# A change to a kernel

A Trainium2 kernel in Tile. Each change is traced through the code before it is run; then its result is given, and at the end why.

## The inputs

From the reference program:

~~~python
kernel_name = 'mk_xattn_ffn_d4_seqx_r8_9a5f14'
~~~

The reference program's inputs, by name, type and shape:

~~~text
x: float32 [32, 64, 256]
ctx_2048: float32 [32, 64, 256]
L0_xattn_gamma: float32 []
L0_ffn_gate_w: float32 [704, 256]
L0_ffn_up_w: float32 [704, 256]
L0_ffn_down_w: float32 [256, 704]
L0_ffn_gate_s: float32 [704]
L0_ffn_up_s: float32 [704]
L0_ffn_down_s: float32 [256]
L1_xattn_Wq: float32 [256, 256]
L1_xattn_bq: float32 [256]
L1_xattn_Wkv: float32 [256, 512]
L1_xattn_bkv: float32 [512]
L1_xattn_Wp: float32 [256, 256]
L1_xattn_bp: float32 [256]
L1_ffn_wq: float32 [256, 2048]
L1_ffn_bq: float32 [2048]
L1_ffn_wk: float32 [256, 2048]
L1_ffn_bk: float32 [2048]
L1_ffn_wv: float32 [256, 2048]
L1_ffn_bv: float32 [2048]
L1_ffn_wo: float32 [2048, 256]
L1_ffn_bo: float32 [256]
L1_ffn_ln1_w: float32 [256]
L1_ffn_ln1_b: float32 [256]
L1_ffn_ln2_w: float32 [256]
L1_ffn_ln2_b: float32 [256]
L1_ffn_w_gate: float32 [256, 4]
L1_ffn_we1: float32 [4, 256, 256]
L1_ffn_be1: float32 [4, 256]
L1_ffn_we2: float32 [4, 256, 256]
L1_ffn_be2: float32 [4, 256]
L2_xattn_w_in: float32 [192, 64]
L2_xattn_b_in: float32 [192]
L2_xattn_w_out: float32 [64, 64]
L2_xattn_b_out: float32 [64]
L2_xattn_w_ct: float32 [64, 64]
L2_xattn_b_ct: float32 [64]
L2_ffn_w1: float32 [1024, 256]
L2_ffn_g1: float32 [256]
L2_ffn_w2: float32 [1024, 256]
L2_ffn_g2: float32 [256]
L2_ffn_w3: float32 [256, 1024]
L2_ffn_g3: float32 [1024]
L3_ffn_gate_w: float32 [8, 256]
L3_ffn_w_gate: float32 [8, 256, 176]
L3_ffn_w_up: float32 [8, 256, 176]
L3_ffn_w_down: float32 [8, 176, 256]
L3_ffn_sw_gate: float32 [256, 352]
L3_ffn_sw_up: float32 [256, 352]
L3_ffn_sw_down: float32 [352, 256]
~~~

## The kernel

This version passes the check below. Parts that the changes do not touch are left out, as marked.

~~~python
from contextlib import ExitStack
import numpy as np
import concourse.bass as bass
import concourse.tile as tile
from concourse import mybir
from concourse._compat import with_exitstack
F32 = mybir.dt.float32
BF = mybir.dt.bfloat16
I16 = mybir.dt.int16
AF = mybir.ActivationFunctionType
ALU = mybir.AluOpType
AX = mybir.AxisListType
PSUM = bass.MemoryType.PSUM
P = 128
T = 2048
D = 256
NT = T // P
NG = 4
RND = 1.5 * 2.0**23
NEG = -1.0e30
# ... lines 21 to 24 left out
def tile_net(ctx: ExitStack, tc: tile.TileContext, a: dict, out: bass.AP):
    nc = tc.nc
    V, S, G, PE = nc.vector, nc.scalar, nc.gpsimd, nc.tensor
# ... lines 28 to 32 left out
    identb = const.tile([P, P], BF, name="identb")
    V.tensor_copy(identb, ident)
    rev = const.tile([P, 8], F32, name="rev")
    nc.sync.dma_start(rev, a["c_rev"])
    ones = const.tile([P, P], F32, name="ones")
    G.memset(ones, 1.0)
    mhalf = const.tile([P, 8], F32, name="mhalf")
    G.memset(mhalf, -0.5)
    xs = [const.tile([P, D], F32, name=f"x{i}") for i in range(NT)]
    cs = [const.tile([P, D], F32, name=f"c{i}") for i in range(NT)]
    def fetch(i):
        nc.sync.dma_start(xs[i], a["x"][i * P : (i + 1) * P, :])
        nc.sync.dma_start(cs[i], a["ctx_2048"][i * P : (i + 1) * P, :])
    AHEAD = 5
    for i in range(AHEAD if STAGES[0] == "A" else NT):
        fetch(i)
    beside = []
    pending = []
    def side_of(stage):
        return ("left", "right")[STAGES.index(stage) % 2]
    between = []
    shared = {}
    def ln_stats(pool, srcs, nm=""):
        n = len(srcs)
        mv = pool.tile([P, n, 2], F32, name=f"mv{nm}")
        for j, src in enumerate(srcs):
            st = pool.tile([P, 6], F32, name="bnst")
            V.bn_stats(st, src)
            V.bn_aggr(mv[:, j, :], st)
        ve = pool.tile([P, n], F32, name="ve")
        V.tensor_scalar(ve, mv[:, :, 1], 1e-5, None, ALU.add)
        rstd = pool.tile([P, n], F32, name=f"rstd{nm}")
        G.tensor_tensor(rstd, ve, mhalf[:, :n], ALU.pow)
        return mv, rstd
    def ln_apply(dst, src, mv, rstd, j):
        V.tensor_scalar(dst, src, mv[:, j, 0:1], rstd[:, j : j + 1], ALU.subtract, ALU.mult)
    def transpose_to(psum, src, tag, name):
        tp = psum.tile([P, 2, P], F32, tag=tag, name=name)
        for c in range(2):
            PE.transpose(tp[:, c, :], src[:, c * P : (c + 1) * P], ident)
        return tp
    def bcast_row(pool, src, n, name):
        t = pool.tile([P, n], F32, name=name)
        nc.sync.dma_start(t, src.partition_broadcast(P) if len(src.shape) == 1 else src.to_broadcast([P, n]))
        return t
    def load(pool, shape, src, name, eng=None):
        t = pool.tile(shape, F32, name=name)
        (eng or nc.sync).dma_start(t, src)
        return t
    def top2(pool, p, n, e):
        masks, vals, cur = [], [], p
        for k in range(2):
            m = pool.tile([P, n], F32, name=f"t2m{k}")
            V.tensor_reduce(m, cur, AX.X, ALU.max)
            key = pool.tile([P, n, e], F32, name=f"t2k{k}")
            V.tensor_tensor(key, cur, bc(m, 2, [P, n, e]), ALU.is_equal)
            V.tensor_tensor(key, key, bc(rev[:, :e], 1, [P, n, e]), ALU.mult)
            km = pool.tile([P, n], F32, name=f"t2km{k}")
            V.tensor_reduce(km, key, AX.X, ALU.max)
            s = pool.tile([P, n, e], F32, name=f"t2s{k}")
            V.tensor_tensor(s, key, bc(km, 2, [P, n, e]), ALU.is_equal)
            masks.append(s)
            vals.append(m)
            if k == 0:
                cur = pool.tile([P, n, e], F32, name="t2p")
                V.scalar_tensor_tensor(cur, s, -4.0, p, ALU.mult, ALU.add)
        return masks, vals
    def softmax_small(pool, logits, n, e):
        m = pool.tile([P, n], F32, name="smm")
        V.tensor_reduce(m, logits, AX.X, ALU.max)
        d = pool.tile([P, n, e], F32, name="smd")
        V.tensor_tensor(d, logits, bc(m, 2, [P, n, e]), ALU.subtract)
        S.activation(d, d, AF.Exp)
        s = pool.tile([P, n], F32, name="sms")
        V.tensor_reduce(s, d, AX.X, ALU.add)
        V.reciprocal(s, s)
        p = pool.tile([P, n, e], F32, name="smp")
        V.tensor_tensor(p, d, bc(s, 2, [P, n, e]), ALU.mult)
        return p
    def operand_buffers(pool, k, b):
        pair = {}
# ... lines 114 to 119 stand in the diff
        k["shift"], k["mask"] = [], []
        for r in range(2):
            sh = pool.tile([P, 4, 32], F32, name=f"shift{r}")
# ... lines 123 to 139 stand in the diff
            for lc in range(2):
                for q in range(4):
# ... lines 142 to 150 stand in the diff
            k["mask"].append(m)
        yield
    def values_of(vmo, lc):
        return vmo[:, lc].rearrange("p c (q z) -> p c q z", z=40)[:, :, :, 0:8]
    def stacked(pool, k, dram, src, kind, i):
        t3 = pool.tile([P, 3, D], BF, name=f"t3{kind}")
        r = pool.tile([P, D], F32, name=f"tr{kind}")
        G.tensor_copy(t3[:, 0, :], src)
        G.tensor_tensor(r, src, t3[:, 0, :], ALU.subtract)
        yield
        G.tensor_copy(t3[:, 1, :], r)
        G.tensor_tensor(t3[:, 2, :], r, t3[:, 1, :], ALU.subtract)
        d3 = dram.tile([P, 3, D], BF, name=f"d3{kind}")
        nc.sync.dma_start(d3, t3)
        return d3
    def stack_rows(k, d3, kind, i):
        st = k["st"][i % 4][kind]
        for a_ in range(3):
            for b_ in range(3):
                t = a_ if kind == "q" else b_
                m = 24 * a_ + 8 * b_
                nc.sync.dma_start(st[m : m + 8], d3[:, t, :].rearrange("(h d) c -> d h c", d=8))
    def stacks(pool, k, dram, q, kk, i):
        dq = yield from stacked(pool, k, dram, q, "q", i)
        yield
        dk = yield from stacked(pool, k, dram, kk, "k", i)
        stack_rows(k, dq, "q", i)
        yield
        stack_rows(k, dk, "k", i)
# ... lines 180 to 186 stand in the diff
            lo, hi = qr[qc]
            for hp in range(8):
                sc = psum.tile([P, 2, D], F32, tag="s1", name=f"s1_{i}_{qc}_{hp}", bufs=2)
                if band is not None:
                    PE.matmul(
                        sc[:, :, lo:hi], identb, band[:, qc, :, lo:hi], start=True, stop=False, skip_group_check=True,
# ... lines 193 to 199 stand in the diff
                yield
        tp = psum.tile([P, 2, P], F32, tag="tp", name=f"nmT_{i}")
# ... lines 202 to 226 stand in the diff
        S.activation(e[:, :, lo:hi], sc[:, :, lo:hi], AF.Exp, scale=scale)
        if band is not None:
            if lc == 0:
                parts = [((0, 64), 64, 1, -1), ((64, 192), 64 - 64, -1, 1)]
            else:
                parts = [((64, 192), 64 - 128 + 64, 1, -1), ((192, 256), 64 + 128 - 192, -1, 1)]
            for (s0, s1), base, step, chan in parts:
                G.affine_select(
                    e[:, :, s0:s1], e[:, :, s0:s1], [[0, 4], [step, s1 - s0]], ALU.is_ge, 0.0,
                    base=base, channel_multiplier=chan,
                )
        yield e
    def product_unit(o, vmo, e, band, u):
        q, lc = divmod(u, 2)
        lo, hi = banded(band)[lc]
        for c in range(4):
            PE.matmul(
                o[32 * c : 32 * c + 32, q // 2, lo:hi], vmo[:, lc, c, 32 * q : 32 * q + 32], e[:, c, lo:hi],
                start=u == 0, stop=q % 2 == 1 and lc == 1, skip_group_check=True,
            )
    def normalised(pool, psum, k, oc, i):
        den = psum.tile([P, D], F32, tag="tp", name=f"den_{i}")
        for r in range(2):
            PE.matmul(den, k["shift"][r], oc[:, r, :], start=r == 0, stop=r == 1)
        yield
        rd = pool.tile([P, D], F32, name="rd")
        for c in range(2):
            V.reciprocal(rd[:, c * P : (c + 1) * P], den[:, c * P : (c + 1) * P])
            yield
        num = pool.tile([P, D], F32, name="num")
        V.tensor_scalar(num, oc[:, 0, :], k["mask"][0], None, ALU.mult)
        V.scalar_tensor_tensor(num, oc[:, 1, :], k["mask"][1], num, ALU.mult, ALU.add)
        yield
# ... lines 260 to 266 stand in the diff
        def operands(i):
            return k["st"][i % 4]["q"], k["st"][i % 4]["k"]
        with tc.manual_schedule():
            for t in range(8 * early - 2, 8 * NT + 47):
                def tile_at(offset):
                    i, r = divmod(t - offset, 8)
                    return i if r == 0 and 0 <= i < NT else None
                def within(offset):
                    i, r = divmod(t - offset, 8)
                    return (i, r) if 0 <= i < NT else None
                prod, att, mx = within(30), within(28), within(16)
                if start is not None:
                    start(t)
                if (i := tile_at(38)) is not None:
                    oc = pool.tile([P, 2, D], F32, name="oc")
                    S.copy(oc, o.pop(i))
                    gens["f", i] = finish(i, oc)
# ... lines 284 to 304 stand in the diff
                        advance(gens.get((kind, i)))
                if att:
                    es[att] = next(unit)
                if prod:
                    i, u = prod
                    if u == 0:
                        o[i] = psum.tile([P, 2, D], F32, tag="o", name=f"o_{i}", bufs=1)
# ... lines 312 to 319 stand in the diff
    def run_A(w, side):
        with ExitStack() as es:
            cp = es.enter_context(tc.tile_pool(name="Ac", bufs=1, side=side))
            pool = es.enter_context(tc.tile_pool(name="Aw", bufs=2, side=side))
            dram = es.enter_context(tc.tile_pool(name="Ad", bufs=4, space=bass.MemoryType.DRAM))
            psum = es.enter_context(tc.tile_pool(name="Ap", bufs=1, space=PSUM))
            k = {}
            parts = attention_constants(cp, k)
            def prepare(i):
                if i < 4:
                    operand_buffers(cp, k, i)
                if i + AHEAD < NT:
                    fetch(i + AHEAD)
                if i == 3:
                    pending.pop()()
                ln = ln_stats(pool, [xs[i]])
                yield
                q = pool.tile([P, D], F32, name="q")
                ln_apply(q, xs[i], *ln, 0)
                yield
                yield
                yield
                yield from stacks(pool, k, dram, q, cs[i], i)
            def start(t):
                if t in (10, 12):
                    next(parts)
            def values(i):
                tp = transpose_to(psum, cs[i], "tp", f"cT_{i}")
                yield
                for lc in range(2):
                    V.tensor_copy(
                        values_of(k["vmo"][i % 2], lc), tp[:, lc, :].rearrange("p (c q d) -> p c q d", c=4, q=4)
                    )
                yield
            def finish(i, oc):
                rd = yield from normalised(pool, psum, k, oc, i)
                V.scalar_tensor_tensor(xs[i], rd, w["gamma"], xs[i], ALU.mult, ALU.add)
                yield
            attention_slots(pool, psum, k, None, SCALE8, prepare, values, finish, start)
    def load_B(wp):
        w = {}
        for nm in ("gate", "up"):
            w[nm] = load(wp, [P, 2, 704], a[f"L0_ffn_{nm}_w"].rearrange("(c p) n -> p c n", p=P), f"w{nm}")
            w[nm + "_s"] = load(wp, [P, 6], a[f"L0_ffn_{nm}_s"], f"s{nm}")
        dn = wp.tile([P, 6, D], F32, name="wdown")
        nc.sync.dma_start(dn[:, 0:5, :], a["L0_ffn_down_w"][0:640, :].rearrange("(c p) n -> p c n", p=P))
        nc.sync.dma_start(dn[0:64, 5, :], a["L0_ffn_down_w"][640:704, :])
        w["down"] = dn
        w["down_s"] = bcast_row(wp, a["L0_ffn_down_s"], D, "sdown")
        return w
    def run_B(w, side):
        with tc.tile_pool(name="Bw", bufs=2, side=side) as pool, tc.tile_pool(
            name="Bp", bufs=1, space=PSUM
        ) as psum:
            other, stats = beside.pop() if beside else (iter(()), iter(()))
            next(other, None)
            for g in range(NG):
                ids = range(4 * g, 4 * g + 4)
                xnT = norm_T(pool, psum, ids)
                hT = pool.tile([P, 6, 512], F32, name="hT")
                for ic in range(6):
                    m = P if ic < 5 else 64
                    gp = psum.tile([P, 512], F32, name="gp", bufs=2)
                    up = psum.tile([P, 512], F32, name="up", bufs=2)
                    for t, nm in ((gp, "gate"), (up, "up")):
                        for c in range(2):
                            PE.matmul(
                                t[:m], w[nm][:, c, ic * P : ic * P + m], xnT[:, c, :], start=c == 0, stop=c == 1
                            )
                    sg = pool.tile([P, 512], F32, name="sg")
                    S.activation(sg[:m], gp[:m], AF.Silu, scale=w["gate_s"][:m, ic : ic + 1])
                    V.scalar_tensor_tensor(
                        hT[:m, ic, :], up[:m], w["up_s"][:m, ic : ic + 1], sg[:m], ALU.mult, ALU.mult
                    )
                    next(other, None)
                for j, i in enumerate(ids):
                    op = psum.tile([P, D], F32, name="op")
                    for ic in range(6):
                        m = P if ic < 5 else 64
                        PE.matmul(
# ... lines 400 to 407 left out
    def norm_T(pool, psum, ids, src=None, wb=None, keep=None):
        src = xs if src is None else src
        mv, rstd = ln_stats(pool, [src[i] for i in ids])
        xnT = pool.tile([P, 2, 512], F32, name="xnT")
        for j, i in enumerate(ids):
            xn = pool.tile([P, D], F32, name="xn")
            ln_apply(xn, src[i], mv, rstd, j)
            if keep is not None:
# ... lines 416 to 418 left out
            if wb is None:
                S.copy(dst, tp)
            else:
                for c in range(2):
                    S.activation(
                        dst[:, c, :], tp[:, c, :], AF.Identity, bias=wb[1][:, c : c + 1], scale=wb[0][:, c : c + 1]
                    )
        return xnT
    def load_C(wp):
# ... lines 428 to 439 left out
        beside.append((keys_and_values(w), w["stats"]))
        return w
    def keys_and_values(w):
# ... lines 443 to 447 left out
        w["kT"] = kT = qkp.tile([P, 8, T], BF, name="kT")
        w["vz"] = vz = qkp.tile([P, NT, 4, 4, 64], BF, name="vz")
# ... lines 450 to 453 left out
        ) as pool, tc.tile_pool(name="C1p", bufs=1, space=PSUM) as psum:
            vall = vp.tile([P, NT, D], F32, name="vall")
            vm = vp.tile([P, D], F32, name="vmax")
            V.memset(vm, 0.0)
            for i in range(NT):
                tp = transpose_to(psum, cs[i], "kv", f"cT_{i}")
                cT = pool.tile([P, 2, P], F32, name="cT")
                S.copy(cT, tp)
# ... lines 462 to 473 left out
                V.tensor_scalar(kk, kk, RND, RND, ALU.add, ALU.subtract)
                G.tensor_tensor(k3, k3, bc(s, 2, [P, H, HD]), ALU.mult)
                kp = pool.tile([P, H, 4, HD], BF, name="kp")
                V.memset(kp[:, :, 3, :], 0.0)
                S.copy(kp[:, :, 0, :], k3)
                G.tensor_tensor(k3, k3, kp[:, :, 0, :], ALU.subtract)
                S.copy(kp[:, :, 1, :], k3)
                G.tensor_tensor(kp[:, :, 2, :], k3, kp[:, :, 1, :], ALU.subtract)
                tb = psum.tile([P, 8, P], BF, tag="tb", name=f"kTp_{i}")
                for hp in range(8):
                    PE.transpose(
                        tb[:, hp, :], kp[:, 2 * hp : 2 * hp + 2].rearrange("p h t d -> p (h t d)"), identb
# ... lines 486 to 506 left out
            for i in range(NT):
# ... lines 508 to 510 left out
            for b in range(4):
                V.tensor_scalar(
                    vz[:, :, :, b, 16 * b : 16 * b + 16], v5[:, :, :, b, :], RND, RND, ALU.add, ALU.subtract
# ... lines 514 to 530 left out
    def run_C(w, side):
        H, HD = 16, 16
        with ExitStack() as es:
# ... lines 534 to 536 left out
            es.enter_context(w["stack"])
# ... lines 538 to 540 left out
            qkp = es.enter_context(tc.tile_pool(name="Cqz", bufs=1, side=side))
            qz = [qkp.tile([P, H, P], BF, name=f"qz{b}") for b in range(2)]
# ... lines 543 to 550 left out
            ) as psum, tc.manual_schedule():
                sq, nsq, sums, av = {}, {}, {}, {}
                def queries(i):
# ... lines 554 to 560 left out
                    S.copy(xnT, tp)
                    yield
                    qp_ = psum.tile([P, D], F32, tag="tp", name=f"qps_{i}")
# ... lines 564 to 568 left out
                    S.copy(qq, qp_)
# ... lines 570 to 577 left out
                    qi = pool.tile([P, H, 4, HD], BF, name="qi")
                    G.tensor_scalar(qi, bc(q3, 2, [P, H, 4, HD]), -RND, 1.0, ALU.add, ALU.mult)
                    yield
                    tb = psum.tile([P, 8, P], BF, tag="tp", name=f"qTp_{i}")
                    for hp in range(8):
                        PE.transpose(
                            tb[:, hp, :], qi[:, 2 * hp : 2 * hp + 2].rearrange("p h t d -> p (h t d)"), identb
# ... lines 585 to 587 left out
                    for b in range(2):
                        S.copy(z[64 * b : 64 * b + 64, :, b, :], tb[64 * b : 64 * b + 64])
                        yield
                def output(i):
                    avs = pool.tile([P, 4, P], F32, name="avs")
                    S.copy(avs, av[i])
# ... lines 594 to 597 left out
                    tp = psum.tile([P, P], F32, tag="tp", name=f"rsT_{i}")
                    PE.transpose(tp[0:H, :], rs, ident)
                    rsT = small.tile([H, P], F32, name="rsT")
                    S.copy(rsT, tp[0:H, :])
                    yield
                    rb = psum.tile([P, 4, P], F32, tag="tp", name=f"rb_{i}")
# ... lines 604 to 609 left out
                    S.copy(rbs, rb)
# ... lines 611 to 613 left out
                    op = psum.tile([P, D], F32, tag="tp", name=f"op_{i}")
# ... lines 615 to 618 left out
                    S.copy(ops, op)
# ... lines 620 to 622 left out
                def scores(n, part):
                    i, h = divmod(n, H)
                    sc = psum.tile([P, 1024], F32, tag="sc", name=f"sc{part}_{n}", bufs=3)
                    for k0 in range(0, 1024, 512):
                        PE.matmul(
                            sc[:, k0 : k0 + 512], qz[i % 2][:, h, :],
                            kT[:, h // 2, 1024 * part + k0 : 1024 * part + k0 + 512], start=True, stop=True,
                        )
                    scs[n, part] = sc
                def product(n, eT):
# ... lines 633 to 635 left out
                    for kt in range(NT):
                        r0 = 64 * (kt % 2)
                        PE.matmul(
                            av[i][r0 : r0 + 64, h // 4, :], vz[:, kt, h // 4, h % 4, :], eT[:, kt, :],
                            start=h == 0 and kt < 2, stop=h == H - 1 and kt >= NT - 2, skip_group_check=True,
# ... lines 641 to 643 left out
                N = NT * H
                LAG = 4
                scs, mxs, es_, eis, eTs = {}, {}, {}, {}, {}
                qs = out_ = iter(())
                def moved(n, part):
                    if part == 0:
                        es_[n] = ep.tile([P, T], F32, name="e", bufs=3)
                        mxs[n] = ep.tile([P, 2], F32, name="mx", bufs=3)
                    e, mx = es_[n][:, 1024 * part : 1024 * part + 1024], mxs[n]
                    V.tensor_scalar(
                        e, scs.pop((n, part)), 1.0, mx[:, 0:1] if part else LOWEST, ALU.mult, ALU.max,
                        accum_out=mx[:, part : part + 1],
# ... lines 656 to 661 left out
                for n in range(N + LAG):
                    i, h = divmod(n, H)
                    if h == 0 and i + 1 < NT:
                        qs = queries(i + 1)
                    if n < N:
# ... lines 667 to 674 left out
                        S.activation(
                            ei, es_.pop(n), AF.Exp, bias=nb, scale=sq[i][:, h : h + 1],
# ... lines 677 to 682 left out
                    if n - 1 in eis:
                        eb = ep.tile([P, T], BF, name="eb", bufs=3)
                        G.tensor_copy(eb, eis.pop(n - 1))
                        eTs[n - 1] = ep.tile([P, NT, P], BF, name="eT", bufs=4)
# ... lines 687 to 693 left out
                    if h in (0, 2, 3, 4, 5, 6, 9, 10, 11):
                        next(qs, None)
# ... lines 696 to 710 left out
    def run_D(w, side):
        with tc.tile_pool(name="Dh", bufs=1, side=side) as hpool:
# ... lines 713 to 715 left out
            hs = [hpool.tile([P, D], F32, name=f"h{i}") for i in range(NT)]
            run_D_attention(w, side, hs)
            run_D_moe(w, side, hs)
    def run_D_attention(w, side, hs):
        scale = 1.0 / float(np.sqrt(128.0))
        NU = 64
        with ExitStack() as es:
            tpool = es.enter_context(tc.tile_pool(name="Dt", bufs=1, side=side))
            wpool = es.enter_context(tc.tile_pool(name="Dws", bufs=2, side=side))
            pool = es.enter_context(tc.tile_pool(name="Dw", bufs=2, side=side))
            psum = es.enter_context(tc.tile_pool(name="Dp", bufs=1, space=PSUM))
            hnT = [tpool.tile([P, 2, 512], F32, name=f"hnT{g}") for g in range(NG)]
            causal = tpool.tile([P, 4, P], BF, name="causalb")
            V.tensor_copy(causal, bc(w["causal"], 1, [P, 4, P]))
            def inputs(g):
# ... lines 731 to 735 left out
                for j, i in enumerate(ids):
# ... lines 737 to 740 left out
                    for c in range(2):
                        S.activation(
                            hnT[g][:, c, j * P : (j + 1) * P], tp[:, c, :], AF.Identity,
                            bias=w["ln1_b"][:, c : c + 1], scale=w["ln1_w"][:, c : c + 1],
# ... lines 745 to 755 left out
            def values(b, j):
# ... lines 757 to 763 left out
                S.copy(vs[b][:, j, :], vp)
            def projections(u):
                b, hh = divmod(u, 4)
                hg, g = divmod(b, NG)
                h = 4 * hg + hh
                _, wq, wk, _ = weights_of(hg)
                qks[u] = []
                for nm, wt, bias in (("q", wq, w["bq"]), ("k", wk, w["bk"])):
                    pp = psum.tile([P, 512], F32, tag="qk", name=f"pp{nm}", bufs=3)
                    for c in range(2):
                        PE.matmul(pp, wt[:, c, hh * P : (hh + 1) * P], hnT[g][:, c, :], start=c == 0, stop=c == 1)
# ... lines 775 to 783 left out
                    qks[u].append(t1)
            def scores(u):
# ... lines 786 to 791 left out
                mx = pool.tile([P, 4], F32, name="mx")
                V.tensor_reduce(mx, sp, AX.X, ALU.max)
                s = pool.tile([P, 4, P], F32, name="s", bufs=3)
                V.tensor_tensor(s, sp, bc(mx, 2, [P, 4, P]), ALU.subtract)
                S.activation(s, s, AF.Exp, scale=scale)
# ... lines 797 to 801 left out
            def transposed(u):
                s = ss.pop(u)
                tp = psum.tile([P, 4, P], F32, tag="tp", name="sTp")
# ... lines 805 to 807 left out
                S.copy(pTs[u], tp)
            def product(u):
                b, hh = divmod(u, 4)
                h = 4 * (b // NG) + hh
                pT = pTs.pop(u)
                op = psum.tile([P, 512], F32, tag="op", name="op")
                for j in range(4):
                    PE.matmul(
                        op[:, j * P : (j + 1) * P], vs[b][:, j, hh * P : (hh + 1) * P], pT[:, j, :],
                        start=True, stop=True,
                    )
                if hh == 0:
                    oTs[b] = pool.tile([P, 4, 512], F32, name="oT")
                S.activation(oTs[b][:, hh, :], op, AF.Identity, bias=w["bvT"][:, h : h + 1])
            def output(b, j):
# ... lines 823 to 826 left out
                for hh in range(4):
                    PE.matmul(yp, oTs[b][:, hh, j * P : (j + 1) * P], wo[:, hh, :], start=hh == 0, stop=hh == 3)
# ... lines 829 to 833 left out
            for u in range(NU + 8):
                b, hh = divmod(u, 4)
# ... lines 836 to 841 left out
                if b >= 2:
                    output(b - 2, hh)
                if u < NU:
# ... lines 845 to 847 left out
                    if b + 1 < NU // 4:
                        values(b + 1, hh)
    def run_D_moe(w, side, hs):
# ... lines 851 to 854 left out
        ) as psum:
# ... lines 856 to 869 left out
            for g in range(NG):
                ids = range(4 * g, 4 * g + 4)
                hT = norm_T(pool, psum, ids, src=hs, wb=(w["ln2_w"], w["ln2_b"]))
                gp = psum.tile([P, 4, 4], F32, tag="tp", name="gpl")
# ... lines 874 to 881 left out
                V.tensor_tensor(e2, m2, m1, ALU.subtract)
# ... lines 883 to 891 left out
                tp = psum.tile([P, 4, P], F32, tag="tp", name="dcombT")
# ... lines 893 to 895 left out
                S.copy(combT, tp[0:4].rearrange("e j t -> e (j t)"))
# ... lines 897 to 921 left out
    def load_E(wp):
        w = {}
        w["band"] = load(wp, [P, 2, D], a["c_band"], "band")
# ... lines 925 to 937 left out
        between.append(lambda psum: first_of_E(w, psum))
        return w
    EARLY = 2
    def first_of_E(w, psum):
# ... lines 942 to 948 left out
        w["bandb"] = cp.tile([P, 2, 2, D], BF, name="bandb")
        V.tensor_copy(w["bandb"], bc(w["band"], 2, [P, 2, 2, D]))
# ... lines 951 to 958 left out
    def operands_of_E(w, pool, psum, i):
# ... lines 960 to 965 left out
        for t, nm in ((0, "q"), (1, "k")):
            pp = psum.tile([P, D], F32, tag="tp", name=f"{nm}p_{i}")
# ... lines 968 to 970 left out
            fs.append(f)
            yield
        yield from stacks(pool, w["k"], w["dram"], fs[0], fs[1], i)
    def run_E(w, side):
        bd = w["bd"]
        with ExitStack() as es:
# ... lines 977 to 980 left out
            es.enter_context(w["cstack"])
            pool = es.enter_context(tc.tile_pool(name="Ew", bufs=2, side=side))
            psum = es.enter_context(tc.tile_pool(name="Ep", bufs=1, space=PSUM))
            k, band, st = w["k"], w["bandb"], w["normed"]
            def prepare(i):
                yield from operands_of_E(w, pool, psum, i)
            def values(i):
                xn = st[i]
                vp = psum.tile([P, 2, P], F32, tag="tp", name=f"vp_{i}")
                for lc in range(2):
                    PE.matmul(vp[:, lc, :], xn[:, lc * P : (lc + 1) * P], bd[:, 2, :], start=True, stop=True)
                yield
                for lc in range(2):
                    V.tensor_tensor(
                        values_of(k["vmo"][i % 2], lc), vp[:, lc, :].rearrange("p (c q d) -> p c q d", c=4, q=4),
# ... lines 996 to 1001 left out
                o2 = psum.tile([P, D], F32, tag="tp", name=f"o2_{i}")
# ... lines 1003 to 1008 left out
                o3 = psum.tile([P, D], F32, tag="tp", name=f"o3_{i}")
# ... lines 1010 to 1013 left out
            attention_slots(pool, psum, k, band, SCALE8, prepare, values, finish, early=EARLY)
    def reserve_F():
        fq = ctx.enter_context(tc.tile_pool(name="Fq", bufs=1, side="left"))
        shared["tern"] = [fq.tile([P, 2048], BF, name=f"tern{k}") for k in range(3)]
        shared["atanh"] = fq.tile([P, 3], F32, name="watanh")
        shared["ternary"] = ternary
    def ternary(side, psum):
        at, tern = shared["atanh"], shared["tern"]
        with tc.tile_pool(name="Fraw", bufs=1, side=side) as tpool, tc.tile_pool(name="Fth", bufs=2, side=side) as pool:
            sw = tpool.tile([P, 3], F32, name="wscale")
            for k in range(3):
                raw = tpool.tile([P, 2048], F32, name="fw")
                src = a[f"L2_ffn_w{k + 1}"].rearrange("(c p) n -> p c n", p=P)
                nc.sync.dma_start(raw.rearrange("p (c n) -> p c n", n=src.shape[2]), src)
# ... lines 1028 to 1030 left out
                tot = psum.tile([P, 1], F32, tag="tp", name="wtot")
# ... lines 1032 to 1036 left out
                for hf in range(2):
                    part_ = slice(hf * 1024, (hf + 1) * 1024)
                    th = pool.tile([P, 1024], I16, name="th")
                    S.activation(th, raw[:, part_], AF.Tanh, scale=rw)
# ... lines 1041 to 1043 left out
            S.activation(a2, sw, AF.Ln, bias=1.0, scale=-1.0)
            V.tensor_tensor(at, at, a2, ALU.subtract)
# ... lines 1046 to 1053 left out
    def run_F(w, side):
# ... lines 1055 to 1058 left out
        at = shared["atanh"]
# ... lines 1060 to 1062 left out
        ) as pool, tc.tile_pool(name="Fp", bufs=1, space=PSUM) as psum, tc.manual_schedule():
# ... lines 1064 to 1067 left out
            st = [{} for _ in range(NT)]
# ... lines 1069 to 1078 left out
            def scales(am, s, at_, n, nm):
                V.tensor_scalar(am, am, s, 1e-4, ALU.mult, ALU.max)
                sc = pool.tile([P, n], F32, name=f"sc{nm}")
                V.reciprocal(sc, am)
                V.tensor_scalar(sc, sc, s, 127.0, ALU.mult, ALU.mult)
                dq = pool.tile([P, n], F32, name=f"dq{nm}", bufs=4)
                V.tensor_tensor(dq, am, at_, ALU.mult)
                return sc, dq
            def first_sizes(i):
                d = st[i]
                xk = pool.tile([P, 2, D], F32, name="xk")
                for k, gain in enumerate((w["g1"], w["g2"])):
                    V.scalar_tensor_tensor(xk[:, k, :], xs[i], d["mv"][:, 0:1], gain, ALU.subtract, ALU.mult)
                am = pool.tile([P, 2], F32, name="am")
                V.tensor_reduce(am, xk, AX.X, ALU.max, apply_absolute_value=True)
                sc, d["dq"] = scales(am, d["s"], at[:, 0:2], 2, "a")
                d["xk"], d["sc"] = xk, sc
            def first_rounding(i):
                d = st[i]
                xq = d["xq"] = pool.tile([P, 2, D], F32, name="xq")
                for k in range(2):
                    S.activation(xq[:, k, :], d["xk"][:, k, :], AF.Identity, bias=up, scale=d["sc"][:, k : k + 1])
            def first_transposes(i):
                d = st[i]
                tp = d["tp"] = psum.tile([P, 2, 2, P], F32, name="xqT")
# ... lines 1104 to 1106 left out
            def first_copy(i):
                d = st[i]
                d["xT"] = pool.tile([P, 2, 2, P], BF, name="xT")
# ... lines 1110 to 1120 left out
            def gates(i):
                d = st[i]
                d["sl"] = pool.tile([P, 2, 512], F32, name="sl")
                for nh in range(2):
                    S.activation(d["sl"][:, nh, :], d["l"][0][:, nh, :], AF.Silu, scale=d["dq"][:, 0:1])
# ... lines 1126 to 1148 left out
            def second_rounding(i):
# ... lines 1150 to 1152 left out
                sc, d["dqb"] = scales(am, d["rr"], at[:, 2:3], 1, "b")
                d["hq"] = pool.tile([P, 1024], F32, name="hq")
                V.tensor_scalar(d["hq"], d["xr"], sc, RND, ALU.mult, ALU.add)
# ... lines 1156 to 1160 left out
            def second_copy(i):
                d = st[i]
                d["hT"] = pool.tile([P, 8, P], BF, name="hT")
# ... lines 1164 to 1175 left out
            for t in range(NT + 6):
# ... lines 1177 to 1180 left out
                ):
                    if 0 <= t - lag < NT:
# ... lines 1183 to 1185 left out
    def run_G(w, side):
        with tc.tile_pool(name="Gw", bufs=2, side=side) as pool, tc.tile_pool(
            name="Gp", bufs=2, space=PSUM
        ) as psum:
            for g in range(NG):
                ids = range(4 * g, 4 * g + 4)
                mv, rstd = ln_stats(pool, [xs[i] for i in ids])
                for j, i in enumerate(ids):
# ... lines 1194 to 1199 left out
                    for b in range(2):
# ... lines 1201 to 1207 left out
                        S.activation(sg, sp, AF.Sigmoid, scale=0.125)
                        sgs.append(sg)
# ... lines 1210 to 1235 left out
    def run_H(w, side):
        with ExitStack() as es:
            cp = es.enter_context(tc.tile_pool(name="Hc", bufs=1, side=side))
            pool = es.enter_context(tc.tile_pool(name="Hw", bufs=2, side=side))
            psum = es.enter_context(tc.tile_pool(name="Hp", bufs=1, space=PSUM))
            owner = cp.tile([96, 1408], BF, name="owner")
            G.memset(owner, 1.0)
            for t in range(3):
                rows = owner[32 * t : 32 * t + 32]
                G.affine_select(rows, rows, [[1, 1408]], ALU.is_ge, 0.0, base=0, channel_multiplier=-176)
                G.affine_select(rows, rows, [[-1, 1408]], ALU.is_ge, 0.0, base=175, channel_multiplier=176)
            shares = []
            for b in range(2):
                t = cp.tile([96, 512], BF, name=f"share{b}")
                V.memset(t, 0.0)
                shares.append(t)
            def routed(g):
                ids = range(4 * g, 4 * g + 4)
                xnT = norm_T(pool, psum, ids)
                gp = psum.tile([P, 4, 8], F32, tag="tp", name="hgp")
# ... lines 1256 to 1260 left out
                sc = softmax_small(pool, gp, 4, 8)
                (s1, s2), _ = top2(pool, sc, 4, 8)
                V.tensor_tensor(s1, s1, s2, ALU.add)
                comb = pool.tile([P, 4, 8], F32, name="comb")
                V.tensor_tensor(comb, sc, s1, ALU.mult)
                tp = psum.tile([P, 4, P], F32, tag="tp", name="combT")
                for j in range(4):
                    PE.transpose(tp[0:8, j, :], comb[:, j, :], ident)
                src = tp[0:8].rearrange("e j t -> e (j t)")
                sh = shares[g % 2]
                r = pool.tile([8, 512], F32, name="shr")
                t = pool.tile([8, 512], BF, name="sht")
                S.copy(sh[0:8], src)
                V.tensor_tensor(r, src, sh[0:8], ALU.subtract)
                G.tensor_copy(t, r)
                G.tensor_copy(sh[32:40], t)
                G.tensor_tensor(sh[64:72], r, t, ALU.subtract)
# ... lines 1278 to 1290 left out
            for g in range(NG):
                xnT, sh = nxt
                outs = None
                for ch in range(14):
# ... lines 1295 to 1297 left out
                    for nm in ("gate", "up"):
# ... lines 1299 to 1301 left out
                        ps.append(pp)
# ... lines 1303 to 1305 left out
                    if late is not None:
# ... lines 1307 to 1321 left out
    def weights(k):
        side = side_of(STAGES[k])
        es = ExitStack()
        if STAGES[k : k + 2] == "EF" or (STAGES[k] == "F" and "tern" not in shared):
            reserve_F()
        wp = es.enter_context(tc.tile_pool(name=f"W{STAGES[k]}", bufs=1, side=side))
        return es, loads[STAGES[k]](wp), side
    cur = weights(0)
    for k, s in enumerate(STAGES):
        nxt = []
        def prefetch(k=k):
            nxt.append(weights(k + 1) if k + 1 < len(STAGES) else None)
        if s == "A":
            pending.append(prefetch)
# ... lines 1336 to 1340 left out
    for i in range(NT):
        nc.sync.dma_start(out[i * P : (i + 1) * P, :], xs[i])
def _constants():
# ... lines 1344 to 1351 left out
    band = np.where(np.abs(q - np.arange(D)[None, None, :]) <= 64, 0.0, NEG).astype(f)
    same = (p[:, None] // 64) == (p[None, :] // 64)
# ... lines 1354 to 1360 left out
    return dict(
        c_ident=ident, c_rowmask=rowmask, c_colmask=colmask, c_sel=sel, c_rev=rev, c_band=band,
# ... lines 1363 to 1395 left out
def kernel(**inputs):
# ... lines 1397 to 1400 left out
    for name, v in _laid_out(inputs).items():
        arrays[f"in_{name}"] = v
        aps[name] = nc.dram_tensor(f"in_{name}", v.shape, mybir.dt.from_np(v.dtype), kind="ExternalInput").ap()
    out = nc.dram_tensor("out", (T, D), F32, kind="ExternalOutput").ap()
# ... lines 1405 to 1408 left out
~~~

## The check

Each version is built for the chip and then run in the instruction-level simulator with its race detector on. The run must end, and the outputs must be finite and agree with the reference within bounds. A version can fail by a data race, a semaphore race, a deadlock, NaN or inf, wrong values, a read of memory that it has not written, or a refusal by the build. The simulator fills memory that was never written with NaN and refuses most reads of bytes that still belong to an earlier tile. Tile gives a tile its slot at its first write; tiles of one tag take their slots in the order in which the code first writes them, while other ready work may be reordered; a deadlock over slots is found when the kernel is built. The race detector takes semaphore waits and drains, with what follows from them, as order. Queue order serves between TensorE's matmuls and transposes, except in the row-tile case below; on another engine it does not order a compute instruction's write after an earlier compute instruction's read, whatever the distance. It also counts as data races, when nothing orders them, two engines on one PSUM bank and 32-partition quadrant, reads included; two matmuls from different row tiles of one tiling mode into one bank and quadrant; and two Pool instructions in which different Q7 cores both read or both write the same 16 partitions, the cores being counted from each operand's start partition. A wait on an engine's compute instruction covers its earlier compute instructions. Most reads of SBUF or PSUM bytes last written under another tensor's name are refused, padding included.

## Change 1, to the kernel above

~~~diff
--- before.py
+++ after.py
@@ -114,6 +114,7 @@
         for kind in "qk":
             pair[kind] = pool.tile([P, 16, D], BF, name=f"st{kind}{b}")
             V.memset(pair[kind][64:P], 0.0)
+        V.memset(pair["k"][96:99], 1.0)
         k.setdefault("st", []).append(pair)
     def attention_constants(pool, k):
         i3 = ident.rearrange("p (c m) -> p c m", m=32)
@@ -123,17 +124,8 @@
             G.memset(sh, 0.0)
             G.tensor_copy(sh[:, :, 16 * r : 16 * r + 16], i3[:, :, 16 - 16 * r : 32 - 16 * r])
             k["shift"].append(sh.rearrange("p c m -> p (c m)"))
-        sel3 = pool.tile([P, 16, P], BF, name="sel3")
-        V.memset(sel3[0:96], 1.0)
-        V.memset(sel3[96:P], 0.0)
-        for t in range(3):
-            G.affine_select(
-                sel3[32 * t : 32 * t + 32], sel3[32 * t : 32 * t + 32], [[-1, 16], [0, P]], ALU.is_equal, 0.0,
-                base=0, channel_multiplier=1,
-            )
-        k["sel3"] = sel3
-        yield
-        k["vmo"], k["nm3"] = [], []
+        yield
+        k["vmo"] = []
         for b in range(2):
             vmo = pool.tile([P, 2, 4, 160], F32, name=f"vmo{b}")
             V.memset(vmo, 0.0)
@@ -142,9 +134,6 @@
                     o = 32 * q + (8 * q + 16) % 32
                     V.memset(vmo[:, lc, :, o : o + 8], 1.0)
             k["vmo"].append(vmo)
-            nm3 = pool.tile([P, D], BF, name=f"nm3{b}")
-            V.memset(nm3, 0.0)
-            k["nm3"].append(nm3)
         for r in range(2):
             m = pool.tile([P, 1], F32, name=f"mask{r}")
             V.tensor_reduce(m, k["shift"][1 - r], AX.X, ALU.add)
@@ -180,7 +169,7 @@
         yield
     def banded(band):
         return [(0, 192), (64, 256)] if band is not None else [(0, D), (0, D)]
-    def score_maxima(pool, psum, k, qs, ks, band, i, nms):
+    def score_maxima(pool, psum, k, qs, ks, band, i):
         qr = banded(band)
         negm = pool.tile([P, 2, 16], F32, name="negm")
         for qc in range(2):
@@ -193,7 +182,7 @@
                     )
                 for hh in range(2):
                     PE.matmul(
-                        sc[:, hh, lo:hi], qs[:, 2 * hp + hh, qc * P : (qc + 1) * P], ks[:, 2 * hp + hh, lo:hi],
+                        sc[:, hh, lo:hi], qs[0:96, 2 * hp + hh, qc * P : (qc + 1) * P], ks[0:96, 2 * hp + hh, lo:hi],
                         start=band is None, stop=True, skip_group_check=band is not None,
                     )
                 V.tensor_reduce(negm[:, qc, 2 * hp : 2 * hp + 2], sc[:, :, lo:hi], AX.X, ALU.max, negate=True)
@@ -202,25 +191,24 @@
         for qc in range(2):
             PE.transpose(tp[0:16, qc, :], negm[:, qc, :], ident)
         src = tp[0:16].rearrange("h c t -> h (c t)")
-        nm3 = k["nm3"][i % 2]
-        S.copy(nm3[0:16], src)
+        nm3 = pool.tile([16, 3, D], BF, name="nm3")
+        S.copy(nm3[:, 0, :], src)
         yield
         r = pool.tile([16, D], F32, name="nmr")
-        t = pool.tile([16, D], BF, name="nmt")
-        V.tensor_tensor(r, src, nm3[0:16], ALU.subtract)
-        G.tensor_copy(t, r)
-        G.tensor_copy(nm3[32:48], t)
-        G.tensor_tensor(nm3[64:80], r, t, ALU.subtract)
-        nms[i] = nm3
-        yield
-    def attend_unit(pool, psum, k, qs, ks, nm3, band, scale, i, u):
+        V.tensor_tensor(r, src, nm3[:, 0, :], ALU.subtract)
+        G.tensor_copy(nm3[:, 1, :], r)
+        G.tensor_tensor(nm3[:, 2, :], r, nm3[:, 1, :], ALU.subtract)
+        yield
+        for t in range(3):
+            nc.scalar.dma_start(qs[96 + t : 97 + t], nm3[:, t, :])
+        yield
+    def attend_unit(pool, psum, k, qs, ks, band, scale, i, u):
         q, lc = divmod(u, 2)
         lo, hi = banded(band)[lc]
         sc = psum.tile([P, 4, D], F32, tag="s2", name=f"s2_{i}_{u}", bufs=2)
         for c in range(4):
             h = 4 * c + q
-            PE.matmul(sc[:, c, lo:hi], ks[:, h, lc * P : (lc + 1) * P], qs[:, h, lo:hi], start=True, stop=False)
-            PE.matmul(sc[:, c, lo:hi], k["sel3"][:, h, :], nm3[:, lo:hi], start=False, stop=True)
+            PE.matmul(sc[:, c, lo:hi], ks[:, h, lc * P : (lc + 1) * P], qs[:, h, lo:hi], start=True, stop=True)
             if c == 1:
                 yield
         e = pool.tile([P, 4, D], F32, name="e", bufs=4)
@@ -260,7 +248,7 @@
         V.tensor_tensor(rd, num, rd, ALU.mult)
         return rd
     def attention_slots(pool, psum, k, band, scale, prepare, values, finish, start=None, early=0):
-        es, o, nms, gens = {}, {}, {}, {}
+        es, o, gens = {}, {}, {}
         def advance(g):
             if g is not None:
                 next(g, None)
@@ -284,21 +272,21 @@
                 if (i := tile_at(-2)) is not None:
                     gens["p", i] = prepare(i)
                 if (i := tile_at(16)) is not None:
-                    gens["m", i] = score_maxima(pool, psum, k, *operands(i), band, i, nms)
+                    gens["m", i] = score_maxima(pool, psum, k, *operands(i), band, i)
                 if (i := tile_at(21)) is not None:
                     gens["v", i] = values(i)
                     advance(gens["v", i])
-                for kind, offset in (("m", 26), ("f", 39), ("m", 25), ("p", 2), ("p", 3), ("f", 44), ("f", 46)):
+                for kind, offset in (("m", 26), ("m", 25), ("f", 39), ("m", 24), ("p", 2), ("p", 3), ("f", 44), ("f", 46)):
                     if (i := tile_at(offset)) is not None:
                         advance(gens.get((kind, i)))
                 if att:
                     i, u = att
-                    unit = attend_unit(pool, psum, k, *operands(i), nms[i], band, scale, i, u)
+                    unit = attend_unit(pool, psum, k, *operands(i), band, scale, i, u)
                     advance(unit)
                 if mx:
                     advance(gens["m", mx[0]])
                 for kind, offset in (
-                    ("f", 39), ("f", 40), ("p", -2), ("p", 1), ("f", 42), ("p", 4), ("f", 43), ("p", 5),
+                    ("f", 39), ("p", -2), ("p", 1), ("f", 42), ("p", 4), ("f", 43), ("p", 5),
                     ("f", 45), ("p", 6), ("f", 46), ("p", 7), ("p", 9),
                 ):
                     if (i := tile_at(offset)) is not None:
@@ -312,8 +300,9 @@
                     product_unit(o[i], k["vmo"][i % 2], es.pop(prod), band, u)
                 if mx:
                     advance(gens["m", mx[0]])
-                if (i := tile_at(21)) is not None:
-                    advance(gens["v", i])
+                for kind, offset in (("f", 39), ("v", 21)):
+                    if (i := tile_at(offset)) is not None:
+                        advance(gens[kind, i])
     SCALE8 = 1.0 / float(np.sqrt(np.float32(8.0)))
     def load_A(wp):
         return {"gamma": load(wp, [P, 1], a["L0_xattn_gamma"].to_broadcast([P, 1]), "gamma")}
~~~

### Trace

1. The diff, hunk by hunk.
- `operand_buffers`: adds `V.memset(pair["k"][96:99], 1.0)` on the K stack.
- `attention_constants`: drops `sel3`, the `nm3` tiles and `k["nm3"]`; keeps a `yield`.
- `score_maxima`: loses `nms`; its score matmul reads `qs[0:96]` and `ks[0:96]`.
- Tail of `score_maxima`: `nm3` becomes a `[16, 3, D]` pool tile; three `nc.scalar.dma_start` put its terms in `qs` rows 96 to 98; one more yield.
- `attend_unit`: one matmul per head with `start=True, stop=True`.
- `attention_slots`: `nms` goes; `m` advances at 24, 25, 26; the `f` advance at 40 becomes a third at 39, at the slot's end.

2. Algebra of the stacks. `stack_rows` writes `st[m : m + 8]` with m = 24a+8b, the largest 48+16 = 64, so rows 0 to 71. `V.memset(pair[kind][64:P], 0.0)` zeroes 64 to 127 beforehand, so 72 to 95 and 99 to 127 stay zero. K rows 96 to 98 hold 1.0 and Q rows 96 to 98 hold the three parts of the negated maximum. A 128-row product gives scores plus hi+mid+lo. Layout: `qs[96+t, h, c]` against `nm3[h, t, c]`: 16 rows of 256 elements into one partition's 16×256 run, head-major on both sides. The values match the removed `sel3` product, which picked row h of three blocks.

3. Could the maxima see old rows 96 to 98 when the buffer is reused by tile i+4? `qs[0:96, 2 * hp + hh, ...]` and `ks[0:96, ...]` leave them out, and rows 72 to 95 are zero. Both operands start at partition 0 with 96 rows, so the contraction agrees. The band matmul with `identb` also starts at row 0, so two different row tiles are not in play in that bank.

4. Are rows 99 to 127 written under this tile's name before the first full read? The memset covers them for each buffer b in `if i < 4: operand_buffers(cp, k, i)`, and tiles use `i % 4`. In stage E the call is in left-out lines, but the buffers come from the same function. The second memset follows the first on VectorE over the same bytes; ScalarE and VectorE queues are strict FIFO by the Trainium skill's PSUM page, and Tile tracks this write-after-write. Start partition 96 with 3 rows is a plain vector operand.

5. Count of `m` advances. Two advances per slot at 16 to 23 give 16, matching 2×8 yields. Advance 17 at 24 does the transposes and `S.copy`; 18 at 25 does `r` and the two Pool instructions; 19 at 26 issues the DMAs. `att` is `within(28)`, so for tile 0 the DMAs come at t=26 and the first product at t=28; tile 7 at 82 and 84; tile 15 at 146 and 148. The write precedes the reads in program order, so Tile makes the matmul wait on the DMA's completion. No `nms[i]` remains in the shown code.

6. Reuse of `qs` rows 96 to 98: tile i's last attend is at 8i+35, while tile i+4 writes at 8i+58. The read is traced before the write and Tile orders the pair by access history. `stack_rows` touches rows 0 to 71 only, so its DMAs and these do not overlap.

7. The single `tp` slot. Does the new lifetime of `nmT` (offset 24 to 25) cross another user? That is residue 0 to 1 modulo 8. At residue 0 the lists hold only `m` 24: offsets 39, 42, 43, 44, 45, 46 have residues 7, 2, 3, 4, 5, 6, and `p` offsets -2, 1, 2, 3, 4, 5, 6, 7, 9 have 6, 1, 2, 3, 4, 5, 6, 7, 1. At residue 1, `m` 25 comes before `p` 1 and `p` 9, which stand in the later list. So nothing claims `tp` in between.

8. Is `den` finished by then? `normalised`: advance one writes `den`, two and three do the reciprocals. All three now sit in slot 39: first list, second list, closing loop. At tile 0 that is t=39, and the next `nmT` is at t=40 (tile 2). With the third advance still at 40, `den` would straddle `nmT`; the added closing `("f", 39)` prevents this. Between them at residue 7 only `p` 7 runs, which in the old order also ran while `den` was live. Total `f` advances are nine before and after, with the fourth at 42 in both, so the left-out `o2` and `o3` steps keep their slots.

9. `advance(gens[kind, i])` in the closing loop: `gens["f", i]` is made at 38 and `gens["v", i]` at 21, so no missing key. In E t begins at 14, before 16 and 21.

10. The constants generator: the `yield` after `shift` and the one at the end still match `if t in (10, 12)`. `vmo` is ready at t=12, before 21. Left-out lines of `first_of_E` are not visible; the yield count is the same there.

11. Pool and banks. `G.tensor_copy(nm3[:, 1, :], r)` then `G.tensor_tensor(nm3[:, 2, :], r, nm3[:, 1, :], ...)` lie on partitions 0 to 15, core 0 alone. VectorE reads `src` in PSUM after reading `nm3[:, 0, :]` that ScalarE wrote from the same bank, so that pair is ordered. `nm3` has two slots in the working pool; its DMAs at 26 precede the next tile's write at 32.

12. Accumulation bits: in `sc` two heads share a 2 KiB bank. The second head's `start=True` clears bits, not data, as the Trainium skill's PSUM page says, and no later matmul adds to the first head. Safe.

13. The DMA operands: destination `[1, 16, 256]`, source `[16, 256]`, equal in elements and dtype, SBUF to SBUF, dim 0 alone stepping partitions on each side. ScalarE may issue HWDGE DMAs. Whether the builder wants equal rank is not stated by the Trainium skill; this is the remaining doubt.

14. Space: 4 KiB of `sel3`, 1 KiB of old `nm3` and 1 KiB of `nmt` go; 3 KiB arrives. It shrinks.

15. Weighing: no order, slot or value fault was found. The riskiest access is the full-height read of `qs[:, h, lo:hi]`; it is closed by the memset of `[64:P]` and the DMA at offset 26 ahead of `within(28)`. The forecast is a pass, with the DMA's rank difference as the residual risk of a refusal.

Verdict before the run: it passes the check (chance of passing: 82 in 100).

### Result

The version passed the check.

## Why change 1 passed

A near version deadlocked:

~~~text
DeadlockException: Deadlock detected!
Tile nmT_2_801 (needed by I-802, InstMatmult from kernel.py::192) is waiting for a slot of tag 'tp' of pool 'Ap' (bufs=1); all of that tag's slots are held by den_0_776.
If the tiles on a line above must be live at the same time, raise bufs= for their tag or give some of them another tag.
  line 1393, in kernel: with tile.TileContext(nc) as tc:
~~~

From that version to this one (the hunks that bear on the fault; 2 others are left out):

~~~diff
--- before.py
+++ after.py
@@ -274,8 +274,8 @@
                 if (i := tile_at(16)) is not None:
                     gens["m", i] = score_maxima(pool, psum, k, *operands(i), band, i)
-                if (i := tile_at(22)) is not None:
+                if (i := tile_at(21)) is not None:
                     gens["v", i] = values(i)
                     advance(gens["v", i])
-                for kind, offset in (("m", 27), ("m", 26), ("f", 40), ("m", 25), ("p", 2), ("p", 3), ("f", 45), ("f", 47)):
+                for kind, offset in (("m", 26), ("m", 25), ("f", 39), ("m", 24), ("p", 2), ("p", 3), ("f", 44), ("f", 46)):
                     if (i := tile_at(offset)) is not None:
                         advance(gens.get((kind, i)))
@@ -287,6 +287,6 @@
                     advance(gens["m", mx[0]])
                 for kind, offset in (
-                    ("f", 40), ("f", 41), ("p", -2), ("p", 1), ("f", 43), ("p", 4), ("f", 44), ("p", 5),
-                    ("f", 46), ("p", 6), ("f", 47), ("p", 7), ("p", 9),
+                    ("f", 39), ("p", -2), ("p", 1), ("f", 42), ("p", 4), ("f", 43), ("p", 5),
+                    ("f", 45), ("p", 6), ("f", 46), ("p", 7), ("p", 9),
                 ):
                     if (i := tile_at(offset)) is not None:
@@ -301,6 +301,7 @@
                 if mx:
                     advance(gens["m", mx[0]])
-                if (i := tile_at(22)) is not None:
-                    advance(gens["v", i])
+                for kind, offset in (("f", 39), ("v", 21)):
+                    if (i := tile_at(offset)) is not None:
+                        advance(gens[kind, i])
     SCALE8 = 1.0 / float(np.sqrt(np.float32(8.0)))
     def load_A(wp):
~~~

The tightest place is the single slot of tag `tp` (pool `bufs=1`), which `den` and `nmT` share. `normalised` writes `den` on its first advance, and the second and third each run one `V.reciprocal` on it. The slot is therefore free only after the third advance.

In the near version the first-list `("f", 40)` and second-list `("f", 40)` gave tile 0 two advances at t=40. The third was the second-list `("f", 41)` at t=41. Tile 2's `("m", 25)` also falls at 25+16=41, in the first list, which is ahead of it. So `nmT_2` asked for the slot while the last read of `den_0` still lay later in the written order. The message names exactly this pair: `nmT_2_801` waiting, `den_0_776` holding.

This version moves the printed `m`, `f` and `v` advances one slot earlier and leaves the `p` offsets as they were, which alone would leave `("m", 24)` ahead of a third advance at 40. It removes that advance and adds `for kind, offset in (("f", 39), ("v", 21))` at the slot's end. All three advances then fall at t=39, before `nmT_2` at 24+16=40.

The deciding rule, one live tile per slot of a `bufs=1` tag, comes from the message. The order of advances comes from the code.

On a chip. No chip run of this version is shown, and a pass in the simulator leaves that open.

The trace in hindsight. The forecast was right. Step 8 decided it: three advances at 39, and the straddle if the third stayed at 40. The near version shows the same relation one slot later.

Step 8 is false in "only `p` 7 runs": at t=39 tile 2's maxima also advance twice (39-16=23, `r`=7), and an attend unit and a product unit of tile 1 run. These use tags `s1`, `s2` and `o`, so the conclusion about `tp` stands.

Step 11 is false in "after reading `nm3[:, 0, :]`": one `V.tensor_tensor` reads both operands.

The pass settles the rank doubt of step 13 for the builder. Steps 4, 8 and 10 leaned partly on left-out lines of stage E.

To carry over. When a hand-written schedule moves the users of a tag with `bufs=1`, work out the slot and the place within it of each tile's last read, and check that it stands before the next tile's first write.
